# A change to a kernel

A Trainium2 kernel in raw Bass. Each change is traced through the code before it is run; then its result is given, and at the end why.

## The inputs

From the reference program:

~~~python
kernel_name = 'mk_xattn_ffn_d1_seqx_r4_268c5f'
~~~

The reference program's inputs, by name, type and shape:

~~~text
x: float32 [2, 1024, 256]
ctx_1024: float32 [2, 77, 256]
mask_BxSxS2_bk1: bool [2, 1024, 77]
L0_xattn_Wq: float32 [256, 1024]
L0_xattn_Wk: float32 [256, 1024]
L0_xattn_Wv: float32 [256, 1024]
L0_xattn_Wo: float32 [1024, 256]
L0_xattn_bo: float32 [256]
L0_ffn_w1: float32 [8, 704, 256]
L0_ffn_w2: float32 [8, 256, 704]
L0_ffn_w3: float32 [8, 704, 256]
L0_ffn_new_w1: float32 [1, 704, 256]
L0_ffn_new_w2: float32 [1, 256, 704]
L0_ffn_new_w3: float32 [1, 704, 256]
L0_ffn_gate_weight: float32 [8, 256]
L0_ffn_new_gate_weight: float32 [1, 256]
L0_ffn_gate_bias: float32 [1]
~~~

## The kernel

This version passes the check below. Parts that the changes do not touch are left out, as marked.

~~~python
from contextlib import ExitStack
import itertools
import numpy as np
import concourse.bass as bass
from concourse import mybir
F32, F16, BF16 = mybir.dt.float32, mybir.dt.float16, mybir.dt.bfloat16
I32, U32, U8 = mybir.dt.int32, mybir.dt.uint32, mybir.dt.uint8
ALU = mybir.AluOpType
ACT = mybir.ActivationFunctionType
AX = mybir.AxisListType
P = 128
B, N, D = 2, 1024, 256
T = B * N
J = 77
# ... lines 15 to 19 left out
PAIRS = HEADS // 2
PJ = 2 * J
KD = D // P
E9 = 9
HID = 704
HC = 6
HB = 2 * HID // P
HCUT = HID // P * P
NT = T // P
TPB = NT // B
NF = (2 * T - E9) // P + E9
TR = T + 2 * P
W13C = KD * 2 * HID
WC = W13C + HC * D
# ... lines 34 to 37 left out
NF2 = NF - NF1
FAR = 65536.0
QC = WC // 4
# ... lines 41 to 45 left out
C_ID, C_TRI, C_IOTA, C_LT, C_TOK, C_P = 0, 128, 256, 384, 465, 481
C_ALL = 483
def at_least(eng, sem, n):
    if n > 0:
        eng.wait_ge(sem, n)
def build(nc, x, ctxT, mask, wq, wk, wv, wo, bo, wt, gate, gbias, consts, out):
    with ExitStack() as ctx:
        def sb(name, shape, dt):
            return ctx.enter_context(nc.sbuf_tensor(name, shape, dt))
        def sem(name):
            return ctx.enter_context(nc.semaphore(name))
        def sems(name, n):
            return [sem(f"{name}{k}") for k in range(n)]
        acc = out
        xn2_rows = nc.dram_tensor("xn2_rows", [TR, D], F32, kind="Internal").ap()
        w_all = sb("w_all", [P, E9 * 2 * WC], F16)
        con = sb("con", [P, C_ALL], F32)
# ... lines 63 to 66 left out
        bo_b = sb("bo_b", [P, D], F32)
# ... lines 68 to 76 left out
        idx_all = sb("idx_all", [P, NF], U32)
        cw_all = sb("cw_all", [P, NF], F32)
        eid = sb("eid", [P, NF], I32)
# ... lines 80 to 82 left out
        ps = ctx.enter_context(nc.psum_tensor("ps", [P, 8, 512], F32))
# ... lines 84 to 90 left out
        LATE = EARLY * 2 * WC
# ... lines 92 to 102 left out
        assert o >= 2 * WC * 2, o
# ... lines 104 to 107 left out
        b_hi, o = lview(o, [B, NCH, D], F16)
        assert o <= (E9 - EARLY) * 2 * WC * 2, o
        o = 2 * WC * 2
# ... lines 111 to 119 left out
        b_lo, o = view(work, o, [B, NCH, D], F16)
        xrb, o = view(work, o, [2, D], F32)
        x1b, o = view(work, o, [2, D], F32)
        xn2b, o = view(work, o, [2, D], F32)
        xn2t, o = view(work, o, [KD, P], F32)
        ROUTE = o
        xbuf, o = view(work, o, [2, D], F32)
        xnb, o = view(work, o, [2, D], F32)
# ... lines 128 to 143 left out
        xg, o = view(work, o, [2, D], F32)
        xs, o = view(work, o, [2, 2 * D], F16)
        xt, o = view(work, o, [2, 2 * KD, P], F16)
        sg, o = view(work, o, [2, HID], F32)
        hs, o = view(work, o, [2, HB * P], F16)
        ht, o = view(work, o, [2, HB, P], F16)
        yb, o = view(work, o, [2, D], F32)
# ... lines 151 to 163 left out
        pro = w_all[:, 2 * WC:LATE]
# ... lines 165 to 172 left out
        wq_sb, o = pview(o, [INNER // P, D], F32)
        wk_sb, o = pview(o, [KD, INNER], F32)
        wv_sb, o = pview(o, [KD, INNER], F32)
        wo_sb, o = pview(o, [INNER // P, D], F32)
# ... lines 177 to 179 left out
        assert o <= 5 * 2 * WC * 2, o
        top_val = con[:, C_TRI:C_TRI + 2 * NT + 6]
        top_idx = con[:, C_TRI + 2 * NT + 6:C_TRI + 4 * NT + 12].bitcast(U32)
        held = con[:, C_TRI + 4 * NT + 12:C_TRI + 4 * NT + 12 + NF].bitcast(I32)
        assert 4 * NT + 12 + NF <= P
        x_all = w_all[:, 0:NT * D * 2].bitcast(F32).rearrange("p (i d) -> p i d", d=D)
        R = {}
# ... lines 187 to 199 left out
                R["ecmp"], _ = view(work, o, [NF2, E9], F32)
            if name == "u1":
                R["ueq2"], o2 = view(work, o, [2, NT, NF2], F16)
            R[name], o = view(work, o, shape, dt)
            o = (o + 3) // 4 * 4
        assert max(o, o2) <= ROUTE_END, (o, o2, ROUTE_END)
        con_in, bc_in, ctx_in, mask_in = (sem(n) for n in ("con_in", "bc_in", "ctx_in", "mask_in"))
        wk_in, wq_in, wv_in = sems("wk_in", 2), sems("wq_in", 4), sems("wv_in", 2)
        wo_in, xall_in, half_mm = sems("wo_in", 2), sems("xall_in", 3), sem("half_mm")
        setup = sem("setup")
        cpy = sem("cpy")
        mask_ok = sem("mask_ok")
        stats1, stat1_ok, rstd1 = sem("stats1"), sem("stat1_ok"), sem("rstd1")
        vz_ok, kv_mm, k_ok = (sem(n) for n in ("vz_ok", "kv_mm", "k_ok"))
        v_half = sems("v_half", 2)
        a_mm, a_hi_ok, a_lo_ok = sem("a_mm"), sem("a_hi_ok"), sem("a_lo_ok")
        b_mm, b_hi_ok, b_lo_ok = sem("b_mm"), sem("b_hi_ok"), sem("b_lo_ok")
        w_in = sems("w_in", SLOTS)
        w_sc_ok, w_hi_ok, w_lo_ok = sem("w_sc_ok"), sem("w_hi_ok"), sem("w_lo_ok")
        x_in, xr_in = sems("x_in", 2), sems("xr_in", 2)
        x1_out, xn2_out, xn2_late = sems("x1_out", 2), sems("xn2_out", 2), sems("xn2_late", 2)
        xn_ok, xt_mm, xh_ok, xl_ok, sc_mm = (sem(n) for n in ("xn_ok", "xt_mm", "xh_ok", "xl_ok", "sc_mm"))
        max_ok, sub_ok, exp_ok, sum_ok, rec_ok, norm_ok = (sem(n) for n in (
            "max_ok", "sub_ok", "exp_ok", "sum_ok", "rec_ok", "norm_ok"))
        pt_mm, ph_ok, pl_ok, out_mm, xb_ok, x1_ok = (sem(n) for n in ("pt_mm", "ph_ok", "pl_ok", "out_mm", "xb_ok", "x1_ok"))
        st_ok, mv_ok, ve_ok, rstd_ok, xn2_ok = (sem(n) for n in ("st_ok", "mv_ok", "ve_ok", "rstd_ok", "xn2_ok"))
        xn2t_mm, xn2t_ok, gate_mm, lg_ok = (sem(n) for n in ("xn2t_mm", "xn2t_ok", "gate_mm", "lg_ok"))
        rt = sem("rt")
        cut_ok, max8_ok = sem("cut_ok"), sem("max8_ok")
        x0_mm, x0h_ok, x0l_ok = sem("x0_mm"), sem("x0h_ok"), sem("x0l_ok")
        s16_ok, rank_mm, top_ok, sig_ok, v1_ok, u1_ok, v2_ok, map_mm, idx_ok, eid_ok, tab_ok, held_ok = (sem(n) for n in (
            "s16_ok", "rank_mm", "top_ok", "sig_ok", "v1_ok", "u1_ok", "v2_ok", "map_mm", "idx_ok", "eid_ok", "tab_ok", "held_ok"))
        zero_ok, zero_out, clear = sem("zero_ok"), sem("zero_out"), sem("clear")
        g_in, s_out = sems("g_in", 2), sems("s_out", 2)
        fxh_ok, fxl_ok, w13_mm, silu_ok, h_ok = (sem(n) for n in (
# ... lines 235 to 240 stand in the diff
        W_PRE = 4
        WARM, WARM_IDS, WARM_OUT = 40, 30, 16
        def on(s, lag):
            return 0 <= s - lag < NT
# ... lines 245 to 251 stand in the diff
            n = t // 2 + (t % 2)
            if t >= 0 and n > 0:
                eng.wait_ge(xt_in[t % 2], 16 * n)
        W_LAST = W_STEP + 2 * EARLY - W_PRE // 2
        def on_w(n):
            return W_STEP <= n < W_LAST
        def w_at(n):
            return W_PRE + 2 * (n - W_STEP)
        def w_place(c):
            if c < W_PRE:
                return 4 * EARLY - W_PRE + c
            return (c - W_PRE + 4) % (4 * EARLY - 4) if c < 4 * EARLY else c
        def w_chunk(c, plane):
            q = w_place(c)
            off = (q // 4) * 2 * WC + plane * WC + (q % 4) * QC
            return w_all[:, off:off + QC]
        def stored(eng, i):
            if i < 0:
                return
            if i < K1:
                eng.wait_ge(xn2_out[i % 2], 16 * (i // 2 + 1))
            else:
                eng.wait_ge(xn2_late[i % 2], 16 * ((i - K1) // 2 + 1))
        def head_col(h):
            return (h % 2 * PAIRS + h // 2) * J
        def chunk_heads(c, r):
            base = r * PAIRS * J
            lo, hi = max(c * P - base, 0), min((c + 1) * P - base, PAIRS * J)
            return range(lo // J, (hi - 1) // J + 1) if lo < hi else range(0)
        def b_bank(k):
            return ps[:, B_BANKS[k], :].rearrange("p (b d) -> p b d", b=B)
        K_BANKS, A_BANKS, V_BANKS = (4, 5, 6, 7), (0, 1, 2, 3), (4, 5, 6)
        B_CHUNKS, B_BANKS = (0, 5, 1, 6, 2, 8, 3, 7, 4, 9), (3, 4, 5, 6, 3, 4, 3, 4, 5, 6)
        RANK_BANK, ID_BANK, CW_BANK, X0_BANK = (0, 5), (1, 6), 5, 4
        WARM_BANK, WARM_LATE = 5, 2
        X_CUTS = (0, 2, 4, NT)
        S_CUTS = (0, 2, 4, 8, 12, NT)
        def rank_of(ph):
            n = (K1 if ph == 0 else NT) + 1
            return ps[:, RANK_BANK[ph], 0:n * E9].rearrange("p (i e) -> p i e", e=E9)
        def map_of(ph):
            if ph == 0:
                return [ps[:, ID_BANK[0], 0:NF1]] + [ps[:, CW_BANK, v * NF1:(v + 1) * NF1] for v in range(2)]
            return [ps[:, ID_BANK[1], v * NF2:(v + 1) * NF2] for v in range(3)]
        block = ctx.enter_context(nc.Block())
        @block.sync
        def _(sp):
# ... lines 299 to 310 left out
            for g in range(4):
# ... lines 312 to 315 left out
                if g == 1:
                    sp.dma_start(con[:], consts).then_inc(con_in, 16)
# ... lines 318 to 342 left out
            def load_xr(i):
                at_least(sp, x1_ok, i - 1)
                sp.dma_start(xrb[:, i % 2], xv[i]).then_inc(xr_in[i % 2], 16)
            def store_x1(i):
                sp.wait_ge(x1_ok, i + 1)
                sp.dma_start(acc[i * P:(i + 1) * P, :], x1b[:, i % 2]).then_inc(x1_out[i % 2], 16)
            def store_xn2(i):
                sp.wait_ge(xn2_ok, i + 1)
                landed = xn2_out[i % 2] if i < K1 else xn2_late[i % 2]
                sp.dma_start(xn2_rows[i * P:(i + 1) * P, :], xn2b[:, i % 2]).then_inc(landed, 16)
            def step(n):
                if on(n, -2) and n >= 0:
                    load_x(n + 2)
                if on(n, LAG_X1 + 1):
                    store_x1(n - LAG_X1 - 1)
                if on(n, LAG_G):
                    store_xn2(n - LAG_G)
                if on(n, 1):
                    load_xr(n - 1)
                if n == 1:
                    load_w(W_PRE - 1)
                if W_STEP <= n + 1 < W_LAST:
                    load_w(w_at(n + 1))
                    load_w(w_at(n + 1) + 1)
                if n == W_LAST:
                    load_w(4 * EARLY)
                    load_w(4 * EARLY + 1)
                if n == W_LAST + 1:
                    load_w(4 * EARLY + 2)
            for n in range(NT + 1):
                step(n)
            store_x1(NT - 3)
            store_xn2(NT - 4)
            store_x1(NT - 2)
            store_xn2(NT - 3)
            load_w(4 * EARLY + 3)
# ... lines 379 to 384 stand in the diff
            def turn_tokens(t):
                at_least(sp, w13_mm, 4 * (t - 1))
                sp.wait_ge(fxl_ok, t)
                sp.dma_start_transpose(out=xt[:, t % 2], in_=xs[:, t % 2]).then_inc(xt_in[t % 2], 16)
            def fstep(n):
                if n == -1:
                    sp.wait_ge(out_mm, NT)
                if n == 1:
                    sp.wait_ge(x1_ok, NT)
                    for k in range(2):
                        sp.wait_ge(x1_out[k], 16 * NT // 2)
                if onf(n, 1):
                    turn_hidden(n - 1)
                if onf(n, -2) and n > -2:
                    turn_tokens(n + 2)
                if n == -1:
                    store_xn2(NT - 1)
                    load_w(4 * E9 - 4)
                    load_w(4 * E9 - 3)
                if n == 0:
                    load_w(4 * E9 - 2)
                if n == 3:
                    load_w(4 * E9 - 1)
            for n in range(F_FIRST, F_LAST):
                fstep(n)
            for k in range(2):
                sp.wait_ge(s_out[k], 16 * (NF // 2))
        @block.tensor
        def _(pe):
            def head_values(w, m, bank):
                for k in range(KD):
                    mm = pe.matmul(ps[:, bank, 0:B * J], w[:, k, m * P:(m + 1) * P], ctx_sb[:, k, :],
                                   start=(k == 0), stop=(k == KD - 1))
                mm.then_inc(kv_mm, 1)
            def key_side(m):
                pe.wait_ge(k_ok, PAIRS if m >= 2 else m + 1)
                pe.wait_ge(wq_in[m // 2], 16)
                at_least(pe, a_lo_ok, 2 * m - 2)
                for k in range(KD):
                    for r in range(2):
                        rows = slice(r * DH, (r + 1) * DH)
                        mm = pe.matmul(ps[:, A_BANKS[2 * (m % 2) + r], k * B * J:(k + 1) * B * J],
                                       wq_sb[rows, m, k * P:(k + 1) * P], kt[rows, m, :], start=(k == 0),
                                       stop=(k == KD - 1), skip_group_check=True)
                        if k == KD - 1:
                            mm.then_inc(a_mm, 1)
# ... lines 431 to 441 left out
            def make_b(g):
# ... lines 443 to 449 left out
                for i in range(len(even)):
                    end = i == len(even) - 1
                    mm = b_product(*even[i], start=(i == 0), stop=(end and not rest))
                    if end:
                        mm.then_inc(half_mm if rest else b_mm, 1)
                    mm = b_product(*odd[i], start=(i == 0), stop=end)
                    if end:
                        mm.then_inc(b_mm, 1)
                if rest:
                    pe.wait_ge(half_mm, 1)
                    for i in range(len(rest)):
                        mm = b_product(*rest[i], stop=(i == len(rest) - 1))
                    mm.then_inc(b_mm, 1)
            def warm(n, bank):
                for _ in range(n):
                    pe.matmul(ps[:, bank, 0:P], onesb[:], onesb[:], start=True, stop=True)
# ... lines 466 to 472 left out
            def norm_turn(i):
# ... lines 474 to 476 left out
                for k in range(KD):
                    mm = pe.transpose(ps[:, 7, k * P:(k + 1) * P], xnb[:, i % 2, k * P:(k + 1) * P], con[:, C_ID:C_ID + P])
                mm.then_inc(xt_mm, 1)
            def scores(i):
# ... lines 481 to 483 left out
                for c, nh in enumerate(SC_H):
                    at_least(pe, sub_ok, 3 * i + (c - 2))
                    w = nh * J
                    dst = ps[:, c, 0:w]
                    pe.matmul(dst.rearrange("p (h j) -> p h j", j=J), idb[:],
                              maskf[:, i * J:(i + 1) * J].unsqueeze(1).to_broadcast([P, nh, J]), start=True, stop=False)
                    for k in range(KD):
                        for lhs, rhs in ((x_h, a_hi_f), (x_l, a_hi_f), (x_h, a_lo_f)):
                            col = b * HJ + k * B * HJ + h0 * J
                            mm = pe.matmul(dst, lhs[:, par, k, :], rhs[:, col:col + w], start=False,
                                           stop=(k == KD - 1 and rhs is a_lo_f))
                    mm.then_inc(sc_mm, 1)
                    h0 += nh
            def prob_turn(i):
                pe.wait_ge(norm_ok, i + 1)
                for g, c0 in enumerate((0, 4, 8)):
# ... lines 500 to 503 left out
                    for c in range(c0, min(c0 + 4, NCH)):
                        mm = pe.transpose(ps[:, 3 + g, (c % 4) * P:(c % 4 + 1) * P], ebuf[i % 2][:, c * P:(c + 1) * P],
                                          con[:, C_ID:C_ID + P])
                    mm.then_inc(pt_mm, 1)
            def project(i):
                b = i // TPB
                at_least(pe, x1_ok, i)
                for c in range(NCH):
                    if c % 4 == 0:
                        pe.wait_ge(pl_ok, 3 * i + c // 4 + 1)
                    for n, (lhs, rhs) in enumerate(((pt_h, b_hi_f), (pt_l, b_hi_f), (pt_h, b_lo_f))):
                        col = b * (NCH * D) + c * D
                        mm = pe.matmul(ps[:, 6, 0:D], lhs[:, c, :], rhs[:, col:col + D],
                                       start=(c == 0 and n == 0), stop=(c == NCH - 1 and n == 2))
                mm.then_inc(out_mm, 1)
            def gate_turn(i):
# ... lines 520 to 523 left out
                for k in range(KD):
                    mm = pe.transpose(ps[:, 7, k * P:(k + 1) * P], xn2b[:, i % 2, k * P:(k + 1) * P], con[:, C_ID:C_ID + P])
                mm.then_inc(xn2t_mm, 1)
            def gate_logits(i):
                pe.wait_ge(xn2t_ok, i + 1)
                for k in range(KD):
                    mm = pe.matmul(ps[:, 7, D:D + E9], xn2t[:, k, :], gate_sb[:, k, :],
                                   start=(k == 0), stop=(k == KD - 1))
                mm.then_inc(gate_mm, 1)
            def ranks(ph):
# ... lines 534 to 537 left out
                rank = ps[:, RANK_BANK[ph], 0:(n + 1) * E9]
                pe.matmul(rank, trib[:], s16.rearrange("p i e -> p (i e)"), start=True, stop=False, skip_group_check=True)
                for i in range(n):
                    mm = pe.matmul(rank[:, (i + 1) * E9:].rearrange("p (i e) -> p i e", e=E9), onesb[:],
                                   s16[:, i, :].unsqueeze(1).to_broadcast([P, n - i, E9]), start=False, stop=(i == n - 1),
                                   skip_group_check=True)
                mm.then_inc(rank_mm, 1)
            def first_ids():
                for q in range(2 * K1):
                    pe.wait_ge(v1_ok, q // K1 + 1)
                    mm = pe.matmul(map_of(0)[0], vhot1[:, q, :], R["u1"][:, q // K1, q % K1, 0, :],
                                   start=(q == 0), stop=(q == 2 * K1 - 1))
                mm.then_inc(map_mm, 1)
            def first_weights():
                pe.wait_ge(u1_ok, 1)
                for q in range(2 * K1):
                    mm = pe.matmul(ps[:, CW_BANK, 0:2 * NF1], vhot1[:, q, :],
                                   R["u1"][:, q // K1, q % K1, 1:3, :].rearrange("p v t -> p (v t)"),
                                   start=(q == 0), stop=(q == 2 * K1 - 1))
                mm.then_inc(map_mm, 1)
            def second_map():
                for q in range(2 * NT):
                    pe.wait_ge(v2_ok, q // 8 + 1)
                    hot = vhot2a[:, q, :] if q < V2 else vhot2b[:, q - V2, :]
                    mm = pe.matmul(ps[:, ID_BANK[1], 0:3 * NF2], hot, u2[:, q // NT, q % NT].rearrange("p v t -> p (v t)"),
                                   start=(q == 0), stop=(q == 2 * NT - 1))
                mm.then_inc(map_mm, 1)
# ... lines 565 to 592 left out
            def first_turn():
                pe.wait_ge(g_in[0], 16)
                pe.wait_ge(pl_ok, 3 * NT)
                for k in range(KD):
                    mm = pe.transpose(ps[:, X0_BANK, k * P:(k + 1) * P], xg[:, 0, k * P:(k + 1) * P], con[:, C_ID:C_ID + P])
                mm.then_inc(x0_mm, 1)
# ... lines 599 to 619 left out
            value_side(0)
            key_side(3)
            pe.wait_ge(con_in, 16)
            norm_turn(0)
            value_side(1)
            for m in range(4, PAIRS):
                key_side(m)
                value_side(m - 2)
            for m in (6, 7):
                value_side(m)
            pe.wait_ge(a_lo_ok, HEADS)
            pe.wait_ge(setup, 1)
            pe.wait_ge(mask_ok, 1)
            for n in range(NT):
                step(n)
            drain()
            def weights(off, n):
                return w_all[:, bass.ds(off, n)]
            def up(t, wbase, after_gates):
                if t == 0:
                    pe.wait_ge(x0l_ok, 1)
                else:
                    turned(pe, t)
                half = HID // 2
                for c in range(4):
                    if c < 2:
                        at_least(pe, silu_ok, 2 * t + (c - 1))
                    else:
                        at_least(pe, h_ok, 2 * t + (c - 3))
                    for k in range(KD):
                        for n, (block, pl) in enumerate(((k, 0), (KD + k, 0), (k, 1))):
                            off = pl * WC + k * 2 * HID + c * half
                            mm = pe.matmul(ps[:, c, 0:half], xt[:, t % 2, block, :], weights(wbase + off, half),
                                           start=(k == 0 and n == 0), stop=(k == KD - 1 and n == 2))
                    mm.then_inc(w13_mm, 1)
                    if c == 1:
# ... lines 656 to 669 stand in the diff
            eids = {0: expert(0)}
            def next_expert(t):
                if t < NF:
                    eids[t] = expert(t)
            pe.wait_ge(w_lo_ok, 4 * EARLY)
            for s in range(NF + 2):
                if s < NF:
                    if s < 8:
                        pe.wait_ge(w_lo_ok, eids[s] * 4 + 4)
                    elif s == 8:
                        pe.wait_ge(w_lo_ok, 4 * E9)
                    up(s, eids[s] * (2 * WC), lambda: next_expert(s + 1))
                if s == 0:
                    gate_turn(NT - 1)
                    gate_logits(NT - 1)
                if s == 2:
                    pe.wait_ge(lg_ok, NT)
                    first_weights()
                if s == 3:
                    ranks(1)
                if s == 10:
# ... lines 691 to 696 stand in the diff
                act.wait_ge(a_mm, h + 1)
                act.activation(a_hi[:, :, :, head_col(h):head_col(h) + J],
                               ps[:, A_BANKS[h % 4], 0:KD * B * J].rearrange("p (k b j) -> p k b j", k=KD, b=B),
                               ACT.Copy).then_inc(a_hi_ok, 1)
            def v_even(m):
                rows, j0 = slice(0, DH), head_col(2 * m)
                act.wait_ge(kv_mm, PAIRS + m + 1)
                act.activation(vz[rows, m % 3, :, j0:j0 + J],
                               ps[rows, V_BANKS[m % 3], 0:B * J].rearrange("p (b j) -> p b j", b=B),
                               ACT.Copy).then_inc(v_half[0], 1)
            for m in range(PAIRS):
                act.wait_ge(kv_mm, m + 1)
                act.activation(kt[:, m, :], ps[:, K_BANKS[m % 4], 0:B * J], ACT.Copy).then_inc(k_ok, 1)
            def b_high(g):
                act.wait_ge(b_mm, 2 * g + 2)
                for k in (2 * g, 2 * g + 1):
                    act.activation(b_hi[:, :, B_CHUNKS[k], :], b_bank(k), ACT.Copy, scale=SP_B).then_inc(b_hi_ok, 1)
            def normalise(i):
                at_least(act, x_in[i % 2], (i // 2) * 16)
                at_least(act, xt_mm, i - 1)
                act.wait_ge(rstd1, 4 * sum(i >= c for c in S_CUTS[:-1]))
                src = x_all[:, i] if i < 2 else xbuf[:, i % 2]
                act.activation(xnb[:, i % 2], src, ACT.Identity, bias=nmr_all[:, i:i + 1],
                               scale=rstd_all[:, i:i + 1]).then_inc(xn_ok, 1)
            def w_high(c):
                act.wait_ge(w_in[c % SLOTS], c // SLOTS * 16 + 16)
                act.activation(stage[:, c % SLOTS, :], stage[:, c % SLOTS, :], ACT.Copy, scale=SP_W).then_inc(w_sc_ok, 1)
                act.wait_ge(w_sc_ok, c + 1)
                act.activation(w_chunk(c, 0), stage[:, c % SLOTS, :], ACT.Copy).then_inc(w_hi_ok, 1)
            def w_direct(c):
                act.wait_ge(w_in[c % SLOTS], c // SLOTS * 16 + 16)
                act.activation(w_chunk(c, 0), stage[:, c % SLOTS, :], ACT.Copy, scale=SP_W).then_inc(w_hi_ok, 1)
            def x_high(i):
                act.wait_ge(xt_mm, i + 1)
                at_least(act, sc_mm, 3 * (i - 1))
                act.activation(x_h[:, i % 2], ps[:, 7, 0:D].rearrange("p (k t) -> p k t", k=KD), ACT.Copy).then_inc(xh_ok, 1)
# ... lines 733 to 735 left out
            def p_high(i):
                at_least(act, out_mm, i)
                for g, (c0, c1) in enumerate(((0, 4), (4, 8), (8, 10))):
                    act.wait_ge(pt_mm, 3 * i + g + 1)
                    act.activation(pt_h[:, c0:c1, :], ps[:, 3 + g, 0:(c1 - c0) * P].rearrange("p (c t) -> p c t", t=P),
                                   ACT.Copy, scale=SP_P).then_inc(ph_ok, 1)
            def gate_copy(i):
                act.wait_ge(xn2t_mm, i + 1)
                at_least(act, gate_mm, i)
                act.activation(xn2t, ps[:, 7, 0:D].rearrange("p (k t) -> p k t", k=KD), ACT.Copy).then_inc(xn2t_ok, 1)
# ... lines 746 to 789 left out
            def first_high():
                act.wait_ge(x0_mm, 1)
                act.activation(xt[:, 0, 0:KD, :], ps[:, X0_BANK, 0:D].rearrange("p (k t) -> p k t", k=KD),
                               ACT.Copy).then_inc(x0h_ok, 1)
# ... lines 794 to 797 left out
            for m in range(3):
                key_pair(m)
            v_even(0)
            normalise(0)
            key_pair(3)
            v_even(1)
            normalise(1)
            x_high(0)
            for m in range(4, PAIRS):
                key_pair(m)
                v_even(m - 2)
            for m in (6, 7):
                v_even(m)
            for n in range(NT):
                step(n)
            act.wait_ge(sc_mm, 3 * NT)
            p_high(NT - 2)
            gate_copy(NT - LAG_G)
            w_direct(4 * EARLY)
            p_high(NT - 1)
            gate_copy(NT + 1 - LAG_G)
            w_direct(4 * EARLY + 1)
            first_high()
            gate_copy(NT - 3)
            w_direct(4 * EARLY + 2)
            def fx_high(t):
                turned(act, t - 2)
                act.wait_ge(g_in[t % 2], (t // 2) * 16 + 16)
                act.activation(xs[:, t % 2, 0:D], xg[:, t % 2], ACT.Copy).then_inc(fxh_ok, 1)
            def silu(t):
                at_least(act, hl_ok, t - 1)
                for c in range(2):
                    act.wait_ge(w13_mm, 4 * t + c + 1)
                    act.activation(sg[:, t % 2, c * HID // 2:(c + 1) * HID // 2], ps[:, c, 0:HID // 2], ACT.Silu,
                                   scale=1.0 / SP_W).then_inc(silu_ok, 1)
            def h_high(t):
# ... lines 834 to 844 stand in the diff
                    fx_high(n + 2)
                if n == -1:
                    gate_copy(NT - 2)
                    w_direct(4 * EARLY + 3)
                    act.wait_ge(out_mm, NT)
                if n == 4:
                    w_direct(4 * E9 - 1)
                if n == 1:
                    sigmoids()
                if onf(n, 0):
                    silu(n)
                if n == 0:
                    gate_copy(NT - 1)
                if n == 3:
                    act.wait_ge(tab_ok, 1)
                    for k in range(2):
                        act.wait_ge(x1_out[k], 16 * NT // 2)
                    stored(act, NT - 2)
                    stored(act, NT - 1)
                if n == NF1 + 3:
                    act.wait_ge(tab_ok, 2)
                if onf(n, 3):
                    weigh(n - 3)
                if n == 2:
                    act.wait_ge(map_mm, 2)
                    w_direct(4 * E9 - 4)
                    w_direct(4 * E9 - 3)
                if n == 3:
                    w_direct(4 * E9 - 2)
            for n in range(F_FIRST, F_LAST):
                fstep(n)
        @block.vector
        def _(dve):
            dve.memset(onesb[:], 1.0)
            dve.memset(xn2t, 0.0).then_inc(zero_ok, 1)
            dve.memset(ebuf[0][:, HJ:HJP], 0.0)
# ... lines 881 to 883 left out
            def v_odd(m):
                rows, j0 = slice(DH, P), head_col(2 * m + 1)
                dve.wait_ge(kv_mm, PAIRS + m + 1)
                dve.tensor_copy(vz[rows, m % 3, :, j0:j0 + J],
                                ps[rows, V_BANKS[m % 3], 0:B * J].rearrange("p (b j) -> p b j", b=B)).then_inc(v_half[1], 1)
            def b_low(g):
                for k in (2 * g, 2 * g + 1):
                    c = B_CHUNKS[k]
                    dve.wait_ge(b_hi_ok, k + 1)
                    dve.scalar_tensor_tensor(out=b_lo[:, :, c, :], in0=b_bank(k), scalar=SP_B, in1=b_hi[:, :, c, :],
                                             op0=ALU.mult, op1=ALU.subtract).then_inc(b_lo_ok, 1)
# ... lines 895 to 902 left out
            def a_low(m):
                for h in (2 * m, 2 * m + 1):
                    dve.wait_ge(a_hi_ok, h + 1)
                    src = ps[:, A_BANKS[h % 4], 0:KD * B * J].rearrange("p (k b j) -> p k b j", k=KD, b=B)
                    cols = slice(head_col(h), head_col(h) + J)
                    dve.tensor_tensor(a_lo[:, :, :, cols], src, a_hi[:, :, :, cols], ALU.subtract).then_inc(a_lo_ok, 1)
# ... lines 909 to 911 left out
            def x_low(i):
                dve.wait_ge(xh_ok, i + 1)
                dve.tensor_tensor(x_l[:, i % 2], ps[:, 7, 0:D].rearrange("p (k t) -> p k t", k=KD), x_h[:, i % 2],
                                  ALU.subtract).then_inc(xl_ok, 1)
            def score_banks():
                h0 = 0
                for c, nh in enumerate(SC_H):
                    yield h0, nh, ps[:, c, 0:nh * J].rearrange("p (h j) -> p h j", j=J)
                    h0 += nh
            def maxima(i):
                for c, (h0, nh, src) in enumerate(score_banks()):
                    dve.wait_ge(sc_mm, 3 * i + (c + 1))
                    dve.tensor_reduce(mx[:, i % 2, h0:h0 + nh], src, AX.X, ALU.max).then_inc(max_ok, 1)
            def shift(i):
                at_least(dve, pt_mm, 3 * (i - 1))
                for c, (h0, nh, src) in enumerate(score_banks()):
                    dve.wait_ge(max_ok, 3 * i + (c + 1))
                    dve.tensor_tensor(ebuf[i % 2][:, h0 * J:(h0 + nh) * J].rearrange("p (h j) -> p h j", j=J), src,
                                      mx[:, i % 2, h0:h0 + nh].unsqueeze(2).to_broadcast([P, nh, J]),
                                      ALU.subtract).then_inc(sub_ok, 1)
# ... lines 932 to 938 left out
            def p_low(i):
                for g, (c0, c1) in enumerate(((0, 4), (4, 8), (8, 10))):
                    dve.wait_ge(ph_ok, 3 * i + g + 1)
                    dve.scalar_tensor_tensor(out=pt_l[:, c0:c1, :],
                                             in0=ps[:, 3 + g, 0:(c1 - c0) * P].rearrange("p (c t) -> p c t", t=P),
                                             scalar=SP_P, in1=pt_h[:, c0:c1, :], op0=ALU.mult,
                                             op1=ALU.subtract).then_inc(pl_ok, 1)
            def residual(i):
# ... lines 947 to 950 left out
                dve.scalar_tensor_tensor(out=x1b[:, i % 2], in0=ps[:, 6, 0:D], scalar=1.0 / (SP_P * SP_B),
# ... lines 952 to 960 left out
            def normalise2(i):
# ... lines 962 to 964 left out
                dve.tensor_scalar(xn2b[:, i % 2], x1b[:, i % 2], mv2[:, i % 2, 0:1], rstd2[:, i % 2], ALU.subtract,
                                  ALU.mult).then_inc(xn2_ok, 1)
            def logits(i):
                dve.wait_ge(gate_mm, i + 1)
                dve.tensor_tensor(lg[:, i, :], ps[:, 7, D:D + E9], gb_b[:], ALU.add).then_inc(lg_ok, 1)
# ... lines 970 to 978 left out
            def w_rest(c):
                dve.wait_ge(w_lo_ok, c)
                dve.wait_ge(w_hi_ok, c + 1)
                dve.scalar_tensor_tensor(out=w_chunk(c, 1), in0=stage[:, c % SLOTS, :], scalar=SP_W, in1=w_chunk(c, 0),
                                         op0=ALU.mult, op1=ALU.subtract).then_inc(w_lo_ok, 1)
# ... lines 984 to 989 left out
            lt = con[:, C_LT:C_LT + E9 * E9].rearrange("p (a b) -> p a b", b=E9)
            def by_expert(a, n):
                return a.unsqueeze(1).to_broadcast([P, n, E9])
            def experts_of(ph):
                lo, hi = (0, K1) if ph == 0 else (K1, NT)
                n = hi - lo
                oh, s16 = r["oh"][:, :, lo:hi], r["s16a"] if ph == 0 else r["s16b"]
                idx = top_idx[:, 0:2 * NT].rearrange("p (i k) -> p k i", k=2)[:, :, lo:hi]
                dve.wait_ge(top_ok, hi)
                for k in range(2):
                    ins = dve.tensor_tensor(oh[:, k], by_expert(con[:, C_IOTA:C_IOTA + E9], n),
                                            idx[:, k].unsqueeze(2).to_broadcast([P, n, E9]), ALU.is_equal)
                link(ins)
                dve.tensor_tensor(s16[:, 0:hi, :], r["oh"][:, 0, 0:hi], r["oh"][:, 1, 0:hi], ALU.add).then_inc(s16_ok, 1)
            def tiles_of(total):
# ... lines 1005 to 1009 left out
                link(dve.tensor_tensor(r["cex"], r["cin"], r["ntl"], ALU.subtract))
# ... lines 1011 to 1024 left out
            def tile_value(out, hot, v, n, nf):
                val = r["val"][:, v - 1, :, 0:n] if v else con[:, C_TOK:C_TOK + n].unsqueeze(1).to_broadcast([P, 2, n])
# ... lines 1027 to 1046 left out
            def rows_of(ph):
# ... lines 1048 to 1050 left out
                for odd in range(2):
                    ins = dve.tensor_scalar(r["pad"][:, odd:n:2], tab[0][:, odd:n:2], 0.0, con[:, C_P + odd:C_P + odd + 1],
# ... lines 1053 to 1056 left out
                link(dve.tensor_tensor(r["ecmp"][:, 0:n], con[:, C_IOTA:C_IOTA + n].unsqueeze(2).to_broadcast([P, n, E9]),
# ... lines 1058 to 1065 left out
            def shares():
# ... lines 1067 to 1073 left out
                link(dve.tensor_tensor(v2, r["cwv"], v1, ALU.subtract))
# ... lines 1075 to 1081 left out
            def second_counts():
                rank = rank_of(1)
                dve.wait_ge(rank_mm, 2)
                link(dve.tensor_tensor(r["g128"], r["lim"], r["first"], ALU.subtract))
                link(dve.tensor_tensor(r["cnt"], rank[:, NT, :], r["g128"], ALU.subtract))
                tiles_of(dve.tensor_scalar(r["cnti"], r["cnt"], float(P - 1), None, ALU.add))
                link(dve.scalar_tensor_tensor(out=r["first"], in0=r["cex"], scalar=float(P), in1=r["g128"], op0=ALU.mult,
                                              op1=ALU.subtract))
# ... lines 1090 to 1143 left out
            def first_low():
                dve.wait_ge(x0h_ok, 1)
                dve.tensor_tensor(xt[:, 0, KD:2 * KD, :], ps[:, X0_BANK, 0:D].rearrange("p (k t) -> p k t", k=KD),
                                  xt[:, 0, 0:KD, :], ALU.subtract).then_inc(x0l_ok, 1)
# ... lines 1148 to 1178 left out
                pick(NT - 3)
                w_rest(4 * EARLY + 1)
            dve.wait_ge(vz_ok, 1)
            for m in range(3):
                a_low(m)
            v_odd(0)
            a_low(3)
            v_odd(1)
            x_low(0)
            for m in range(4, PAIRS):
                a_low(m)
                v_odd(m - 2)
            for m in (6, 7):
                v_odd(m)
            dve.wait_ge(xall_in[1], 16)
            stats1_of(2, 4)
            aggregate1(1)
            for n in range(NT):
                step(n)
            drain()
            def first_shares():
                shares()
                link(tile_value(r["u1"][:, :, :, 1, :], ueq1, 1, K1, NF1))
                tile_value(r["u1"][:, :, :, 2, :], ueq1, 2, K1, NF1).then_inc(u1_ok, 1)
            def fx_low(t):
                dve.wait_ge(fxh_ok, t)
                dve.tensor_tensor(xs[:, t % 2, D:2 * D], xg[:, t % 2], xs[:, t % 2, 0:D], ALU.subtract).then_inc(fxl_ok, 1)
            def hidden(t):
                for c in range(2):
                    cols = slice(c * HID // 2, (c + 1) * HID // 2)
                    dve.wait_ge(silu_ok, 2 * t + c + 1)
                    dve.wait_ge(w13_mm, 4 * t + c + 3)
                    dve.scalar_tensor_tensor(out=sg[:, t % 2, cols], in0=ps[:, 2 + c, 0:HID // 2], scalar=1.0 / SP_W,
                                             in1=sg[:, t % 2, cols], op0=ALU.mult, op1=ALU.mult).then_inc(h_ok, 1)
            def h_low(t):
                dve.wait_ge(hh_ok, t + 1)
# ... lines 1215 to 1221 stand in the diff
                    tile_weights(0)
                if onf(n, -2) and n > -2:
                    fx_low(n + 2)
                if n == -1:
                    w_rest(4 * EARLY + 2)
                    normalise2(NT - 1)
                    logits(NT - 2)
                    pick(NT - 2)
                    w_rest(4 * EARLY + 3)
                if n == 4:
                    w_rest(4 * E9 - 1)
                if onf(n, 0):
                    hidden(n)
                if n == 0:
                    logits(NT - 1)
                    pick(NT - 1)
                    experts_of(1)
                if n == 1:
                    first_shares()
                if n == 2:
                    w_rest(4 * E9 - 4)
                    w_rest(4 * E9 - 3)
                if n == 3:
                    w_rest(4 * E9 - 2)
                    second_counts()
                if n == 4:
                    second_slots()
                if n == 5:
                    link(tile_hot(r["ueq2"], NT, NF2))
                    tile_value(u2[:, :, :, 0, :], r["ueq2"], 0, NT, NF2)
                if n == 6:
                    for v in range(1, 3):
                        tile_value(u2[:, :, :, v, :], r["ueq2"], v, NT, NF2)
                if n == 7:
                    for k in range(2):
                        dve.wait_ge(x1_out[k], 16 * NT // 2)
# ... lines 1258 to 1269 left out
        @block.gpsimd
        def _(pool):
# ... lines 1272 to 1282 left out
            pool.tensor_copy(idb[:], con[:, C_ID:C_ID + P])
            pool.tensor_copy(trib[:], con[:, C_TRI:C_TRI + P])
            pool.tensor_copy(iota16[:], con[:, C_IOTA:C_IOTA + P]).then_inc(setup, 1)
# ... lines 1286 to 1290 left out
            def w_low(c):
                pool.wait_ge(w_hi_ok, c + 1)
                pool.tensor_tensor(w_chunk(c, 1), stage[:, c % SLOTS, :], w_chunk(c, 0), ALU.subtract).then_inc(w_lo_ok, 1)
# ... lines 1294 to 1312 left out
                if n == 0:
                    w_low(0)
                    w_low(1)
                if on(n, 1):
                    norm(n - 1)
                if n == 1:
                    w_low(2)
                    rstd_first(2)
                    w_low(W_PRE - 1)
                if n in (5, 9):
                    rstd_first(n // 4 + 2)
                if on_w(n):
                    w_low(w_at(n))
                if on(n, LAG_X1):
                    rstd(n - LAG_X1)
            for n in range(NT + 1):
                step(n)
            bias(NT - 1)
            pool.wait_ge(idx_ok, 1)
            pool.wait_ge(zero_out, 64)
            pool.wait_ge(pt_mm, 3 * NT)
            stored(pool, K1 - 2)
            stored(pool, K1 - 1)
            def gather(t):
                at_least(pool, g_in[t % 2], (t // 2) * 16)
                if t == 2:
                    pool.wait_ge(x0_mm, 1)
                at_least(pool, fxl_ok, t - 2)
                pool.indirect_dma_start(out=xg[:, t % 2], out_offset=None, in_=xn2_rows[0:K1 * P, :] if t < NF1 else xn2_rows,
                                        in_offset=bass.IndirectOffsetOnAxis(ap=idx_all[:, t:t + 1], axis=0)
                                        ).then_inc(g_in[t % 2], 16)
            def held_by(t):
                if t < 3 or t == NF1 or t >= NF:
                    return None
                pool.wait_ge(held_ok, 1 if t < NF1 else 2)
                return pool.value_load(held[0:1, t:t + 1], min_val=0, max_val=16)
# ... lines 1349 to 1360 stand in the diff
            def fstep(n):
                if n == 4:
                    for k in range(2):
                        pool.wait_ge(x1_out[k], 16 * NT // 2)
                if onf(n, 4):
                    scatter(n - 4, more.pop(n - 4, None))
                    more[n - 3] = held_by(n - 3)
                if n + 3 == NF1:
                    pool.wait_ge(idx_ok, 2)
                    stored(pool, NT - 2)
                    stored(pool, NT - 1)
                if n == -1:
                    rstd(NT - 2)
                    rstd(NT - 1)
                if onf(n, -3):
                    gather(n + 3)
            for n in range(F_FIRST, F_LAST):
                fstep(n)
def shape_constants():
    c = np.zeros((P, C_ALL), np.float32)
    p = np.arange(P)
    c[:, C_ID:C_ID + P] = np.eye(P)
    c[:, C_TRI:C_TRI + P] = p[:, None] < p[None, :]
    c[:, C_IOTA:C_IOTA + P] = p[None, :]
    c[:, C_LT:C_LT + E9 * E9] = (np.arange(E9)[None, :] <= np.arange(E9)[:, None]).reshape(-1)
    c[:, C_TOK:C_TOK + NT] = np.arange(NT)[None, :] * P + p[:, None] - T
    c[:, C_P] = p
    c[:, C_P + 1] = p + P
    return c
def kernel(**inputs):
    import concourse.bacc as bacc
    from concourse.bass_utils import run_bass_kernel_spmd
    a = {k: np.asarray(v) for k, v in inputs.items()}
    w1 = np.concatenate([a["L0_ffn_w1"], a["L0_ffn_new_w1"]])
    w2 = np.concatenate([a["L0_ffn_w2"], a["L0_ffn_new_w2"]])
    w3 = np.concatenate([a["L0_ffn_w3"], a["L0_ffn_new_w3"]])
    w13 = np.concatenate([w1, w3], axis=1).reshape(E9, 2 * HID, KD, P).transpose(0, 3, 2, 1).reshape(E9, P, W13C)
    w2t = np.concatenate([w2.transpose(0, 2, 1), w2.transpose(0, 2, 1)[:, HCUT:HID]], axis=1)
    w2t = w2t.reshape(E9, HC, P, D).transpose(0, 2, 1, 3).reshape(E9, P, HC * D)
    arrays = {
        "x": a["x"].reshape(T, D),
        "ctxT": a["ctx_1024"].reshape(B * J, D).T,
# ... lines 1403 to 1419 left out
    out = nc.dram_tensor("out_rows", (TR, D), F32, kind="ExternalOutput").ap()
    build(nc, *args, out)
    r = run_bass_kernel_spmd(nc, [ins], core_ids=[0])
    return r.results[0]["out_rows"][:T].reshape(B, N, D)
~~~

## The check

Each version is built for the chip and then run in the instruction-level simulator with its race detector on. The run must end, and the outputs must be finite and agree with the reference within bounds. A version can fail by a data race, a semaphore race, a deadlock, NaN or inf, wrong values, a read of memory that it has not written, or a refusal by the build. The simulator fills memory that was never written with NaN and refuses most reads of bytes that still belong to an earlier tile.

## Change 1, to the kernel above

~~~diff
--- before.py
+++ after.py
@@ -235,6 +235,7 @@
             "fxh_ok", "fxl_ok", "w13_mm", "silu_ok", "h_ok"))
         hh_ok, hl_ok, w2_mm, y_ok = (sem(n) for n in ("hh_ok", "hl_ok", "w2_mm", "y_ok"))
         xt_in, ht_in = sems("xt_in", 2), sems("ht_in", 2)
+        end_mm, endh_ok, endl_ok = sem("end_mm"), sem("endh_ok"), sem("endl_ok")
         xv = x.rearrange("(i p) d -> i p d", p=P)
         LAG_OUT, LAG_X1, LAG_XN2, LAG_G = 2, 3, 4, 5
         W_STEP = 2
@@ -245,7 +246,8 @@
         def cap(n):
             return min(n, NT)
         F_FIRST, F_LAST = -3, NF + 5
-        Y_BANKS = (7, 4)
+        Y_BANKS, END_BANKS, T_END = (7, 4), (5, 6), NF - 1
+        end_lo = xt[:, T_END % 2, 0, :]
         def onf(s, lag):
             return 0 <= s - lag < NF
         def turned(eng, t):
@@ -379,6 +381,8 @@
             store_x1(NT - 1)
             store_xn2(NT - 2)
             def turn_hidden(t):
+                if t == T_END:
+                    return
                 at_least(sp, w2_mm, t - 1)
                 sp.wait_ge(hl_ok, t + 1)
                 sp.dma_start_transpose(out=ht[:, t % 2], in_=hs[:, t % 2]).then_inc(ht_in[t % 2], 16)
@@ -656,14 +660,28 @@
                         after_gates()
             def down(t, wbase):
                 at_least(pe, y_ok, t - 1)
-                pe.wait_ge(ht_in[t % 2], (t // 2) * 16 + 16)
+                if t == T_END:
+                    pe.wait_ge(endh_ok, 3)
+                    pe.wait_ge(endl_ok, 2)
+                else:
+                    pe.wait_ge(ht_in[t % 2], (t // 2) * 16 + 16)
                 for c in range(HC):
                     terms = ((c, 0), (HC + c, 0), (c, 1)) if c < HC - 1 else ((c, 0), (c, 1))
+                    if t == T_END and c == HC - 1:
+                        terms = ((c, 0), (None, 0), (c, 1))
                     for n, (block, pl) in enumerate(terms):
-                        mm = pe.matmul(ps[:, Y_BANKS[t % 2], 0:D], ht[:, t % 2, block, :],
-                                       weights(wbase + (pl * WC + W13C + c * D), D),
-                                       start=(c == 0 and n == 0), stop=(c == HC - 1 and n == 1))
+                        lhs = end_lo if block is None else ht[:, t % 2, block, :]
+                        mm = pe.matmul(ps[:, Y_BANKS[t % 2], 0:D], lhs, weights(wbase + (pl * WC + W13C + c * D), D),
+                                       start=(c == 0 and n == 0), stop=(c == HC - 1 and n == len(terms) - 1))
                 mm.then_inc(w2_mm, 1)
+            def end_turn():
+                pe.wait_ge(h_ok, 2 * NF)
+                for g, blocks in enumerate((range(4), range(4, HC))):
+                    for c in blocks:
+                        w = min(P, HID - c * P)
+                        mm = pe.transpose(ps[0:w, END_BANKS[g], (c % 4) * P:(c % 4 + 1) * P],
+                                          sg[:, T_END % 2, c * P:c * P + w], con[:, C_ID:C_ID + P])
+                    mm.then_inc(end_mm, 1)
             def expert(t):
                 pe.wait_ge(eid_ok, 1 if t < NF1 else 2)
                 return pe.value_load(eid[0:1, t:t + 1], min_val=0, max_val=E9 - 1)
@@ -691,6 +709,8 @@
                     second_map()
                 if s >= 2:
                     down(s - 2, eids.pop(s - 2) * (2 * WC))
+                if s == T_END:
+                    end_turn()
         @block.scalar
         def _(act):
             def a_high(h):
@@ -834,11 +854,24 @@
                 at_least(act, ht_in[t % 2], (t // 2) * 16)
                 act.wait_ge(h_ok, 2 * t + 2)
                 act.activation(hs[:, t % 2, 0:HID], sg[:, t % 2], ACT.Copy).then_inc(hh_ok, 1)
+            def end_high(g):
+                act.wait_ge(end_mm, g + 1)
+                src = ps[:, END_BANKS[g], :].rearrange("p (c t) -> p c t", t=P)
+                if g == 0:
+                    act.activation(ht[:, T_END % 2, 0:4, :], src, ACT.Copy).then_inc(endh_ok, 1)
+                else:
+                    act.activation(ht[:, T_END % 2, 4, :], src[:, 0, :], ACT.Copy).then_inc(endh_ok, 1)
+                    act.activation(ht[0:P // 2, T_END % 2, 5, :], src[0:P // 2, 1, :], ACT.Copy).then_inc(endh_ok, 1)
             def weigh(t):
                 act.wait_ge(w2_mm, t + 1)
                 at_least(act, s_out[t % 2], (t // 2) * 16)
                 act.activation(yb[:, t % 2], ps[:, Y_BANKS[t % 2], 0:D], ACT.Copy, scale=cw_all[:, t:t + 1]).then_inc(y_ok, 1)
             def fstep(n):
+                if n == T_END + 1:
+                    weigh(n - 3)
+                    for g in range(2):
+                        end_high(g)
+                    return
                 if onf(n, 1):
                     h_high(n - 1)
                 if onf(n, -2) and n > -2:
@@ -1215,7 +1248,24 @@
                 dve.tensor_tensor(hs[:, t % 2, HID:HC * P], sg[:, t % 2, HCUT:HID], hs[:, t % 2, HCUT:HID], ALU.subtract)
                 dve.tensor_tensor(hs[:, t % 2, HC * P:HB * P], sg[:, t % 2, 0:HCUT], hs[:, t % 2, 0:HCUT],
                                   ALU.subtract).then_inc(hl_ok, 1)
+            def end_low(g):
+                src = ps[:, END_BANKS[g], :].rearrange("p (c t) -> p c t", t=P)
+                hi = ht[:, T_END % 2]
+                if g == 0:
+                    dve.wait_ge(end_mm, 1)
+                    dve.memset(hi[P // 2:P, 5, :], 0.0)
+                    dve.memset(end_lo[P // 2:P, :], 0.0)
+                    dve.wait_ge(endh_ok, 1)
+                    dve.tensor_tensor(hi[:, HC:HC + 4, :], src, hi[:, 0:4, :], ALU.subtract).then_inc(endl_ok, 1)
+                else:
+                    dve.wait_ge(endh_ok, 3)
+                    dve.tensor_tensor(hi[:, HC + 4, :], src[:, 0, :], hi[:, 4, :], ALU.subtract)
+                    dve.tensor_tensor(end_lo[0:P // 2, :], src[0:P // 2, 1, :], hi[0:P // 2, 5, :], ALU.subtract).then_inc(endl_ok, 1)
             def fstep(n):
+                if n == T_END + 1:
+                    for g in range(2):
+                        end_low(g)
+                    return
                 if onf(n, 1):
                     h_low(n - 1)
                 if n == 3:
@@ -1349,12 +1399,12 @@
             def scatter(t, more):
                 landed = (t + 1) // 2 * 16
                 at_least(pool, s_out[t % 2], (t // 2) * 16)
-                pool.wait_ge(y_ok, t + 1)
                 if more is None:
                     at_least(pool, s_out[1 - t % 2], landed)
                 else:
                     pool.wait_ge(s_out[1 - t % 2], more + (landed - 16))
                     pool.sem_inc(clear, 1)
+                pool.wait_ge(y_ok, t + 1)
                 pool.indirect_dma_start(out=acc, out_offset=bass.IndirectOffsetOnAxis(ap=idx_all[:, t:t + 1], axis=0),
                                         in_=yb[:, t % 2], in_offset=None, compute_op=ALU.add).then_inc(s_out[t % 2], 16)
             more = {}
~~~

### Trace

1. Hunks in order.
 - Semaphores `end_mm`, `endh_ok`, `endl_ok` are added.
 - `END_BANKS` = (5, 6), `T_END` = NF-1, and `end_lo`, a view of `xt` block 0, are added.
 - `turn_hidden` returns early for `T_END`.
 - `down` gets other waits, terms and a stop index for `T_END`; `end_turn` transposes `sg` into banks 5 and 6.
 - `end_turn` is called at s == T_END.
 - Scalar: `end_high` writes `ht`; `fstep` gets an early return.
 - Vector: `end_low` writes `ht` and `end_lo`; `fstep` gets an early return.
 - Pool: the `y_ok` wait in `scatter` moves below the `s_out` waits.

2. Constants. T = 2048, so NF = (4096-9)//128 + 9 = 31 + 9 = 40, and T_END = 39 with slot 1. Y_BANKS[1] = 4, HCUT = 640, HC = 6, HB = 11. F_LAST = 45. About 120 semaphores exist by the printed declarations, apart from the unprinted SLOTS; three more stay well below the 256 that the Trainium skill gives.

3. Does the early return on the scalar engine drop work? It fires at n = 40. There `onf(40, 1)` gave `h_high(39)`, the replaced step. `fx_high(42)` and `silu(40)` are out of range, and `onf(40, 3)` gave `weigh(37)`, which the branch calls as `weigh(n - 3)`. The printed conditions on small n do not match 40. For `n == NF1 + 3` to match, NF1 would have to be 37, with NF2 = 3; `u1` and `ueq2` are sized for an early first part, but the value is not printed. The first part covers only K1 < NT token tiles, so it is likely the smaller one. No dropped wait is shown.

4. On the vector engine n = 40 gave `h_low(39)`, now replaced; `fx_low(42)` and `hidden(40)` are out of range. Lines 1258 to 1269 are left out, after the n == 7 case; nothing printed places work at n = 40.

5. Does anything still wait for the dropped increments? `hh_ok` and `hl_ok` now end at 39. `silu(39)` needs `hl_ok` 38, and `turn_hidden(38)` needs `hl_ok` 39, given by `h_low(38)` at n = 39. `ht_in[1]` ends after odd tiles 1 to 37, which is 19 × 16. Its next consumer would be `down(39)`, which now waits on `endh_ok` and `endl_ok`. `down(38)` needs `ht_in[0]` at 19·16+16 = 320, and the 20 even tiles give 320. This closes.

6. Deadlock around the end. PE at s = 39 runs `up(39)`, `down(37)`, `end_turn`.
 - `end_turn` waits `h_ok` 80. `hidden(39)` on the vector engine at n = 39 gives it after `silu_ok` 80 and `w13_mm` 160; `up(39)` has already issued these.
 - Scalar at n = 40 waits `w2_mm` 38, from `down(37)`, then `end_mm` 1 and 2. `weigh(37)` also needs `s_out[1]` at 18·16 = 288, through `scatter(35)`, which needs `y_ok` 36 from n = 38.
 - `down(39)` at s = 41 needs `y_ok` 38 (`weigh(37)`), `endh_ok` 3 and `endl_ok` 2.
 - `end_high` increments 1 + 2 = 3, and `end_low` increments 1 + 1 = 2. `end_low(1)` waits `endh_ok` 3, and nothing in `end_high` waits on the vector engine. No cycle.

7. Is `sg` slot 1 complete when transposed? `hidden(39)` writes both column halves before `h_ok` reaches 80, and no later tile writes it. For c = 5, w = min(128, 704-640) = 64, so the read is columns 640:704, inside HID. The output is `ps[0:64, 6, 128:256]`; blocks 0 to 3 fill bank 5's 512 columns, and block 4 takes `ps[:, 6, 0:128]`. A PE transpose is `in.T @ identity`; a [128, 64] input gives [64, 128]. Input, identity and PSUM are all fp32, as in `gate_turn`. The identity at C_ID = 0:128 is outside the reused range, which starts at C_TRI = 128.

8. Are banks 5 and 6 free? `ranks(1)` and `first_weights` use bank 5, `second_map` bank 6. Those PE writes are far earlier in PE order. Their vector reads (`second_counts` and the mapping steps) precede `hidden(39)` on the vector queue, and the Trainium skill calls that queue strict FIFO, so `h_ok` 80 follows them. Scalar reads, if any, precede `silu(39)`, whose `silu_ok` `hidden(39)` waited on. `up` uses banks 0 to 3 and `down` banks 7 and 4.

9. Bank collisions inside the new code. Scalar reads bank 5 after `end_mm` 1 while PE may still fill bank 6: different banks. Vector reads bank 5 only after `endh_ok` 1, while scalar may be on bank 6. Vector reads bank 6 only after `endh_ok` 3, when both scalar reads of it are done. `down(38)` on PE writes bank 7. `down(39)` writes bank 4 after `weigh(37)` read it. The bank × quadrant rule of the Trainium skill is kept.

10. Could `ht[:, 1]` be overwritten while in use? Its last reader, `down(37)`, is issued before the transposes that give `end_mm`, and MATMULs complete in program order, as the Trainium skill states. Both `end_high` and the memsets follow an `end_mm` wait. The DMA that filled it landed before `down(37)` by its `ht_in[1]` wait. `turn_hidden(38)` writes slot 0 only.

11. Is `end_lo`, block 0 of `xt[:, 1]`, still needed? `up(39)` is its last reader and precedes `end_turn` on PE; `dve.wait_ge(end_mm, 1)` stands before the `end_lo` memset. No `turn_tokens` beyond 39 exists, and the DMA for 39 landed before `up(39)` through `turned`. It closes.

12. Are all bytes read by `down(39)` written? Blocks 0–3 and 4: `end_high`. Block 5: rows 0–63 by scalar, rows 64–127 by `memset(hi[P // 2:P, 5, :], 0.0)`. Blocks 6–9: `end_low(0)`; block 10: `end_low(1)`. `end_lo` rows 0–63 come from `end_low(1)`, rows 64–127 from the memset. The scalar and vector writes of block 5 cover disjoint partitions. The unincremented writes sit before the last vector instruction, whose `endl_ok` fires after them on the FIFO. Unread stale PSUM at bank 6 rows 64–127, columns 128:256, is excluded by `src[0:P // 2, 1, :]`.

13. Values. In the old layout, block 5 held hi in rows 0–63 and lo in rows 64–127, with `w2t` repeating rows HCUT:HID. Now rows 64–127 are zero, and lo in `end_lo` rows 0–63 meets the same `w2` rows. The terms (5,0), (None,0), (5,1) give hi·Whi + lo·Whi + hi·Wlo, dropping only lo·Wlo. For c < 5 the low block is HC + c = 6 to 10, matching `hi[:, HC:HC + 4, :]` and `hi[:, HC + 4, :]`. Stop falls on c = 5, n = 2 for T_END and n = 1 otherwise, so each group closes once.

14. Operand legality. `src[:, 0:4]` is [128, 4, 128], equal to `ht[:, 1, 0:4, :]`. Each vector subtraction has one PSUM input and one SBUF input, starting at partition 0. The memsets start at partition 64. Nothing on Pool touches PSUM.

15. The moved `y_ok` wait. It still stands before the `indirect_dma_start`, so `yb` is written. The `s_out` waits depend on earlier scatters already issued by the same queue, so waiting for them first makes no cycle. `clear` is incremented earlier, and no printed line waits on it. For t = 5, `s_out[0]` is awaited at 32 + `more`, and only scatters 0, 2, 4 (48 at most) have been issued, as before.

16. Weighing. No fault was found on the printed lines. The riskiest access is the vector memset and write into `xt` block 0, live for `up(39)`; `dve.wait_ge(end_mm, 1)` closes it. The remaining risk lies in unprinted lines around n = 40. The forecast is that the version passes.

Verdict before the run: it passes the check (chance of passing: 88 in 100).

### Result

The version passed the check. It also gave the right result on a Trainium2 chip.

## Why change 1 passed

A near version failed with a data race:

~~~text
PsumBankConflict: PSUM bank conflict (core 0): DVE READ(ps) and the earlier Activation READ(ps) both use PSUM bank 6, partitions 0-31, and nothing orders them: the earlier instruction is Activation instruction #419 and engine DVE is only synchronized with Activation instructions through #418.
Prior Instruction I-12533 : ACT Activation out=[dt.float16@work_set+10752:[[18664, 64], [1, 128]]] in=[dt.float32@ps_set+3200:[[4096, 64], [1, 128]], 0, 1, 0] func=ActivationFunctionType.Copy  update:S[endh_ok]++1
[cut]
~~~

From that version to this one:

~~~diff
--- before.py
+++ after.py
@@ -1259,7 +1259,6 @@
                     dve.tensor_tensor(hi[:, HC:HC + 4, :], src, hi[:, 0:4, :], ALU.subtract).then_inc(endl_ok, 1)
                 else:
-                    dve.wait_ge(endh_ok, 2)
+                    dve.wait_ge(endh_ok, 3)
                     dve.tensor_tensor(hi[:, HC + 4, :], src[:, 0, :], hi[:, 4, :], ALU.subtract)
-                    dve.wait_ge(endh_ok, 3)
                     dve.tensor_tensor(end_lo[0:P // 2, :], src[0:P // 2, 1, :], hi[0:P // 2, 5, :], ALU.subtract).then_inc(endl_ok, 1)
             def fstep(n):
~~~

The place that could most easily have broken is bank 6 between the scalar and vector engines. `end_high(1)` reads it twice: block 4 from `src[:, 0, :]`, then rows 0–63 of block 5 from `src[0:P // 2, 1, :]`, giving `endh_ok` 2 and 3. `end_low(1)` reads the same bank from partition 0.

In this version `dve.wait_ge(endh_ok, 3)` stands before both vector reads, so both scalar reads are complete.

The near version waited only for 2 before the subtraction into `hi[:, HC + 4, :]`. The second scalar read could then still be running. The message names that pair: a 64-partition Activation read updating `endh_ok`, and a DVE read of bank 6, partitions 0-31, synchronized only through #418, one short of #419. The columns differ (0:128 against 128:256), so no data is shared; the bank is.

The deciding rule is in both the message and a skill page: two engines may not access one PSUM bank × 32-partition quadrant at once, reads against reads included. The Trainium skill reports such a read pair raising `PSUM_COLLISION` on trn2 with mostly wrong data when the two overlap in time, so the near version could harm a chip run (not run).

Bank 5 is guarded alike by `dve.wait_ge(endh_ok, 1)`.

The trace in hindsight. Step 9 decided it: "Vector reads bank 6 only after `endh_ok` 3, when both scalar reads of it are done" is the exact order that the near version lacked. Step 16 ranked the `xt` block 0 write as riskiest; the near version shows bank 6 was an equally narrow place.

Step 15 is false in "only scatters 0, 2, 4 (48 at most) have been issued": for t = 5 the queue has issued scatters 0 to 4, and only the three even ones raise `s_out[0]`. Step 6 is false in "`up(39)` has already issued these" as far as `silu_ok` 80 goes: `up(39)` issues the matmuls that give `w13_mm` 160, while `silu_ok` 80 comes from `silu(39)` on the scalar engine, which waits only on `w13_mm` and `hl_ok`, so there is still no cycle.

Steps 3, 4 and 8 rested partly on left-out lines: NF1's value, the vector `fstep` tail, and the readers of the rank and map banks. The pass settles those doubts for the simulator, and the chip run gave the right result.

To carry over. When two engines evacuate one PSUM bank in several instructions, check that the second engine's first read waits for the first engine's last access to that bank and quadrant, even when the columns are disjoint and both only read.
